# A change to a kernel

A Trainium2 kernel in raw Bass. Each change is traced through the code before it is run; then its result is given, and at the end why.

## The inputs

From the reference program:

~~~python
kernel_name = 'mk_conv_seq_d4_conv_nhwc384_r4_cfc780'
~~~

The reference program's inputs, by name, type and shape:

~~~text
x: float32 [16, 56, 56, 96]
L0_conv_mask_matrix: float32 [1024, 1, 49, 49]
L0_conv_norm1_scale: float32 [96]
L0_conv_norm1_bias: float32 [96]
L0_conv_qkv_w: float32 [96, 288]
L0_conv_qkv_b: float32 [288]
L0_conv_rel_bias_table: float32 [169, 12]
L0_conv_proj_w: float32 [96, 96]
L0_conv_proj_b: float32 [96]
L0_conv_norm2_scale: float32 [96]
L0_conv_norm2_bias: float32 [96]
L0_conv_mlp_w1: float32 [96, 384]
L0_conv_mlp_b1: float32 [384]
L0_conv_mlp_w2: float32 [384, 96]
L0_conv_mlp_b2: float32 [96]
L1_conv_norm1_w: float32 [96]
L1_conv_norm1_b: float32 [96]
L1_conv_qkv_w: float32 [96, 288]
L1_conv_qkv_b: float32 [288]
L1_conv_rel_bias_table: float32 [169, 12]
L1_conv_proj_w: float32 [96, 96]
L1_conv_proj_b: float32 [96]
L1_conv_norm2_w: float32 [96]
L1_conv_norm2_b: float32 [96]
L1_conv_mlp_w1: float32 [96, 384]
L1_conv_mlp_b1: float32 [384]
L1_conv_mlp_w2: float32 [384, 96]
L1_conv_mlp_b2: float32 [96]
L2_conv_norm1_w: float32 [96]
L2_conv_norm1_b: float32 [96]
L2_conv_qkv_w: float32 [288, 96]
L2_conv_qkv_b: float32 [288]
L2_conv_rel_bias_table: float32 [169, 12]
L2_conv_proj_w: float32 [96, 96]
L2_conv_proj_b: float32 [96]
L2_conv_norm2_w: float32 [96]
L2_conv_norm2_b: float32 [96]
L2_conv_fc1_w: float32 [384, 96]
L2_conv_fc1_b: float32 [384]
L2_conv_fc2_w: float32 [96, 384]
L2_conv_fc2_b: float32 [96]
L3_conv_ln1_g: float32 [96]
L3_conv_ln1_b: float32 [96]
L3_conv_qkv_w: float32 [96, 288]
L3_conv_qkv_b: float32 [288]
L3_conv_proj_w: float32 [96, 96]
L3_conv_proj_b: float32 [96]
L3_conv_rpb_table: float32 [169, 4]
L3_conv_ln2_g: float32 [96]
L3_conv_ln2_b: float32 [96]
L3_conv_fc1_w: float32 [96, 384]
L3_conv_fc1_b: float32 [384]
L3_conv_ln3_g: float32 [384]
L3_conv_ln3_b: float32 [384]
L3_conv_fc2_w: float32 [384, 96]
L3_conv_fc2_b: float32 [96]
~~~

## The kernel

This version passes the check below. Parts that the changes do not touch are left out, as marked.

~~~python
import numpy as np
import concourse.bass as bass
from concourse import mybir
from contextlib import ExitStack
F32 = mybir.dt.float32
ALU = mybir.AluOpType
ACT = mybir.ActivationFunctionType
AX = mybir.AxisListType
B, H, W, C = 16, 56, 56, 96
WS, SHIFT = 7, 3
N = WS * WS
NWR = H // WS
PAIRS_IMG = NWR * NWR // 2
ROW2 = 64
TOK = ROW2 + WS * WS
PAIR = 2 * N
IMGS = 4
GROUPS = B // IMGS
NP = IMGS * PAIRS_IMG
QUAD = 4
NQ = NP // QUAD
HID = 4 * C
HC = HID // 128
LAYERS = 4
EPS = 1e-5
HEADS = [12, 12, 12, 4]
KEYROW = 4 * N
TABLE = 2 * WS - 1
P = 128
# ... lines 30 to 44 left out
class Unit:
    def __init__(self, index, count, offset=0, pairs=0, pair_count=None):
        self.base, self.count, self.offset = index, count, offset
        self.pairs, self.pair_count = pairs, pair_count
        self.static = isinstance(index, int)
    def __add__(self, d):
        return Unit(self.base, self.count, self.offset + d, self.pairs, self.pair_count)
    def __sub__(self, d):
        return self + -d
    def pair(self, d):
        return Unit(self.pairs, self.pair_count, self.offset * QUAD + d)
    @property
    def index(self):
        return self.base + self.offset
    @property
    def done(self):
        return self.count + self.offset + 1
def constants():
# ... lines 63 to 84 left out
def build(nc, d, x_in, out):
    ctx = ExitStack()
    with ctx:
        def sb(name, shape):
            return ctx.enter_context(nc.sbuf_tensor(name, shape, F32))
        def sem(name):
            return ctx.enter_context(nc.semaphore(name))
        x = sb("x", [PAIR, 2 * NP, C])
        mask0 = sb("mask0", [TOK, 2, QUAD, N])
        mv = sb("mv", [PAIR, NP, 2])
        rstd = sb("rstd", [PAIR, NP])
        vpe = sb("vpe", [PAIR, NP])
        neghalf = sb("neghalf", [PAIR, QUAD])
        eps = sb("eps", [PAIR, QUAD])
        bst = sb("bst", [PAIR, 2, QUAD, 6])
        agg = sb("agg", [PAIR, 2, QUAD, 2])
        isum = sb("isum", [PAIR, IMGS])
        imean = sb("imean", [PAIR, IMGS])
        ident = sb("ident", [P, P])
        kmask = sb("kmask", [C, 2, 4])
        vmask = sb("vmask", [2 * N, 64])
        vones = sb("vones", [2 * N, 2])
# ... lines 107 to 114 left out
        bias = [sb(f"bias{l}", [P, 1 if l == 0 else 4, HEADS[l] * N]) for l in range(LAYERS)]
        xn = sb("xn", [PAIR, QUAD, C])
        hT = sb("hT", [C + 1, QUAD, 2, 2, N])
        QT = sb("QT", [C, 2, QUAD, PAIR])
        room = sb("room", [P, 2 * QUAD * 2 * KEYROW])
        S = sb("S", [TOK, 2, 12 * N])
        mx = sb("mx", [TOK, 2, 12])
        PT = sb("PT", [PAIR, 2, 6, 2, N])
        Vroom = sb("Vroom", [PAIR, 2 * QUAD * 2 * 108])
        rec = sb("rec", [TOK, QUAD * 12])
        Ot = sb("Ot", [TOK, QUAD, C])
        OT = sb("OT", [C + 1, QUAD, PAIR])
# ... lines 127 to 129 left out
        G = sb("G", [P, 2, HC, QUAD * PAIR])
# ... lines 131 to 135 left out
        Vbd = Vroom[:, :].rearrange("p (s j w t n) -> p s j w t n", s=2, j=QUAD, w=2, t=6)
        Vbd3 = Vroom[:, 0:2 * QUAD * 2 * 100].rearrange("p (s j w t n) -> p s j w t n", s=2, j=QUAD, w=2, t=2)
        mask4 = G[:, 0, 0, 0:4 * N].rearrange("p (a b) -> p a b", a=4)
        ps = ctx.enter_context(nc.psum_tensor("ps", [P, 8, 512], F32))
# ... lines 140 to 148 left out
        s_fin = sem("group_finished")
        a_xn, a_t1, a_ht, a_v0, a_v0e, a_k, a_ke, a_q, a_qe, a_v2, a_v2e = (sem(n) for n in (
            "xn_ready", "xnT_done", "hT_ready", "v_first_done", "v_first_ready", "k_done", "k_ready",
            "q_done", "q_ready", "v_second_done", "v_second_ready"))
        a_mb, a_sc, a_bi, a_mx, a_sub, a_exp, a_pt, a_pte = (sem(n) for n in (
            "bias_masked", "scores_done", "biased", "max_ready", "sub_ready", "exp_ready", "PT_done", "PT_ready"))
        a_pv, a_rec, a_o, a_ot, a_ote, a_y, a_res = (sem(n) for n in (
            "pv_done", "recip_ready", "o_ready", "OT_done", "OT_ready", "y_done", "residual_done"))
        s_mask = [sem("mask_even_loaded"), sem("mask_odd_loaded")]
        s_ones = sem("output_pads_set")
        s_stand = sem("waits_held")
        (x_bn, x_agg, x_mv), (a_bn, a_agg, a_mv), (m_bn, m_agg, m_mv) = (
            [sem(f"{when}_{what}") for what in ("bn_stats_done", "bn_aggr_done", "mean_var_kept")]
            for when in ("load", "attention", "mlp"))
        s_chain = sem("norm_chain")
        s_nm = sem("norm_mean_ready")
        s_avg = sem("average_done")
        s_pow = sem("image_rstd_ready")
        s_ve = sem("token_var_eps_ready")
        s_rstd = sem("token_rstd_ready")
        m_xn, m_c2, m_t, m_h, m_w1, m_g, m_w2, m_res = (sem(n) for n in (
            "mlp_xn_ready", "mlp_bias_added", "mlp_xnT_done", "mlp_hT_ready", "mlp_w1_done",
            "mlp_gelu_ready", "mlp_w2_done", "mlp_residual_done"))
        l_w1, l_g, l_bn, l_mv, l_vp, l_pow, l_n, l_t, l_e = (sem(n) for n in (
            "ln3_w1_done", "ln3_gelu_ready", "ln3_bn_done", "ln3_mean_var", "ln3_var_eps", "ln3_rstd",
            "ln3_normed", "ln3_T_done", "ln3_T_ready"))
        block = ctx.enter_context(nc.Block())
        Sps = ps[0:TOK, 0:3, 0:KEYROW]
        PTps = ps[0:PAIR, 3:5, 0:3 * P].rearrange("p b (g q) -> p b g q", q=ROW2)
        O_BANK, Z_BANK, X_BANK = 5, 6, 7
# ... lines 179 to 183 left out
        LAYER_WAITS = LAYERS * NP
        LAYER_QUADS = LAYERS * NQ
        RSTD_PHASES = 2 * LAYERS - 2
        def quad_steps(eng, base, body, full=4):
            skew, unroll = 2, 2
            pbase = base * QUAD if isinstance(base, int) else eng.snap(base * QUAD)
            for i in range(-skew, full):
                body(Unit(0, base, i, 0, pbase), i, lambda d: 0 <= i + d < NQ)
            with eng.Fori(full, NQ - skew - unroll + 1, unroll) as r:
                n = eng.snap(base + r)
                r4 = eng.snap(r * QUAD)
                n4 = eng.snap(pbase + r4)
                nc.disable_value_cache = False
                for j in range(unroll):
                    body(Unit(r, n, j, r4, n4), j, lambda d: True)
                nc.disable_value_cache = True
            for i in range(NQ - skew, NQ + skew + 1):
                body(Unit(0, base, i, 0, pbase), i, lambda d: 0 <= i + d < NQ)
        def outputs_of(nh):
            width = 2 * (C // nh) + 2
            return ps[0:TOK, O_BANK, 0:QUAD * width * nh // 2].rearrange("p (j b n) -> p j b n", j=QUAD, n=width)
        def stand(eng):
            eng.sem_inc(s_stand, 1)
        def waits(eng):
            def wait(s, p):
                if not (p.static and p.index < 0):
                    eng.wait_ge(s, p.done)
            return wait
        def runs():
            A = NWR
# ... lines 214 to 242 left out
        def mask_quad(sp, g, q, slot):
            for w in range(2):
                src = bass.AP(d["L0_conv_mask_matrix"].tensor,
                              (g * NP + q * QUAD) * (2 * N * N) + w * N * N,
                              [[N, N], [2 * N * N, QUAD], [1, N]])
                sp.dma_start(mask0[ROW2 * w:ROW2 * w + N, slot, :, :], src).then_inc(s_mask[slot], 16)
        def mask_stream(sp, g):
            with sp.Fori(2, NQ, 2) as q:
                for j in range(2):
                    sp.wait_ge(a_mb, g * NP + q * QUAD + (j - 1) * QUAD)
                    mask_quad(sp, g, q + j, j)
        TOK_DMAS = len(list(runs()))
        LOADS = TOK_DMAS
        n_const = [0]
        def stage(l):
            return room[:, 12 * N * l:12 * N * l + HEADS[l] * N]
        def load_bias(eng, l, loaded):
            nh = HEADS[l]
            for r in range(WS):
                staged = stage(l)[WS * r:WS * (r + 1), :].rearrange("p (h a b) -> p h a b", h=nh, a=WS)
                for rk in range(WS):
                    src = bass.AP(d[names(l)["table"]].tensor, (r + rk) * TABLE,
                                  [[1, WS], [TABLE * TABLE, nh], [1, WS]])
                    eng.dma_start(staged[:, :, rk, :], src).then_inc(loaded, 16)
        @block.sync
        def _(sp):
            def load(dst, src):
                sp.dma_start(dst, src).then_inc(s_const, 16)
                n_const[0] += 16
# ... lines 272 to 279 left out
                def row(name):
                    return d[k[name]].rearrange("(a n) -> a n", a=1)
                def col(name):
                    return d[k[name]].rearrange("(n a) -> n a", a=1)
# ... lines 284 to 302 left out
            with sp.Fori(1, GROUPS) as g:
                tokens(sp, g, False, s_x)
                sp.wait_ge(a_mb, g * NP)
                for q in range(2):
                    mask_quad(sp, g, q, q)
# ... lines 308 to 321 left out
        def _(pool):
# ... lines 323 to 335 left out
            for l in range(LAYERS):
                pool.dma_start(stage(l)[ROW2:ROW2 + N, :], stage(l)[0:N, :]).then_inc(s_bsec, 16)
            with pool.Fori(0, GROUPS) as g:
                xb = pool.snap((g % 2) * NP, min_val=0, max_val=NP)
                for l in range(LAYERS):
                    base = pool.snap(g * LAYER_QUADS + l * NQ)
                    mbase = base
                    def norm(k):
                        if l == 0:
                            pool.wait_ge(s_nm, g * 2 + k + 1)
                            pool.tensor_tensor(rstd[:, 0:IMGS], vpe[:, 0:IMGS], neghalf[:, 0:IMGS],
                                               ALU.pow).then_inc(s_pow, 1)
                    def token_rstd(first, phase):
                        count = (g * RSTD_PHASES + phase) * NQ
                        count = count + first.index // QUAD if first.static else pool.snap(count + first.index // QUAD)
                        four = bass.ds(first.index, QUAD)
                        pool.tensor_tensor(rstd[:, four], mv[:, four, 1], eps[:, :], ALU.add).then_inc(s_ve, 1)
                        pool.wait_ge(s_ve, count + 1)
                        stand(pool)
                        pool.tensor_tensor(rstd[:, four], rstd[:, four], neghalf[:, :], ALU.pow).then_inc(s_rstd, 1)
                    norm(0)
                    wait = waits(pool)
                    n = HEADS[l] * N
                    def masked(quad, j, s):
                        if s == 0:
                            loaded = (g * NQ + quad.index - j % 2 + 2) * 16
                            pool.wait_ge(s_mask[j % 2], loaded if quad.static else pool.snap(loaded))
                        masks_of = mask0[:, j % 2, s, :].unsqueeze(1).to_broadcast([TOK, 12, N])
                        pool.tensor_tensor(masked_bias[:, s % 2, :, :],
                                           bias[0][0:TOK, 0, :].rearrange("p (h k) -> p h k", k=N), masks_of,
                                           ALU.add).then_inc(a_mb, 1)
                    def attend(i, j, on):
                        for s in range(QUAD):
                            if l == 0 and s < 3 and on(0):
                                masked(i, j, s + 1)
                            if l == 0 and s == 3 and on(1):
                                masked(i + 1, j + 1, 0)
                            if on(0):
                                wait(a_mx, i.pair(s))
                                v = S[:, s % 2, 0:n].rearrange("p (h k) -> p h k", k=N)
                                m = mx[:, s % 2, 0:HEADS[l]].unsqueeze(2).to_broadcast([TOK, HEADS[l], N])
                                pool.tensor_tensor(v, v, m, ALU.subtract).then_inc(a_sub, 1)
                            if s == 0 and l > 0 and on(-3):
                                wait(a_mv, i - 3)
                                token_rstd(Unit((i - 3).index * QUAD, None), 2 * l - 1)
                    quad_steps(pool, base, attend, 4)
                    norm(1)
                    mwait = waits(pool)
                    def mlp(i, j0, on):
                        s = j0 % 2
                        if on(1):
                            p = i + 1
                            mwait(m_xn, p)
                            v = x[:, bass.ds(xb + p.index * QUAD, QUAD), :]
# ... lines 390 to 394 left out
                        if l == LAYERS - 1 and on(0):
                            pool.wait_ge(l_vp, g * NQ + i.index + 1)
                            pool.tensor_tensor(r3[:, s, :], vp3[:, s, :], neghalf[:, 0:QUAD],
                                               ALU.pow).then_inc(l_pow, 1)
                    quad_steps(pool, mbase, mlp)
        @block.scalar
        def _(act):
            act.wait_ge(s_memset, 2)
            load_bias(act, 0, s_braw0)
            act.wait_ge(s_const, n_const[0])
            with act.Fori(0, GROUPS) as g:
                for l in range(LAYERS):
                    base = act.snap(g * LAYER_QUADS + l * NQ)
                    mbase = base
                    wait = waits(act)
                    nh = HEADS[l]
                    blocks = nh // 2
                    def attend(i, j, on):
                        o = (j + 1) % 2
                        kind = 0 if nh == 12 else 1
                        def key_slot(a):
                            return act.activation(
                                Kbd[:, o, :, :, a, :].rearrange("p j w n -> p (j w) n"),
                                Kps.rearrange("p (g n) -> p g n", n=N), ACT.Copy, scale=kmask[:, kind, a:a + 1])
                        for s in range(QUAD):
                            e = (s + 1) % 2
                            prior = i.pair(s - 1)
                            has_prior = on(-1) if s == 0 else on(0)
                            if has_prior:
                                wait(a_sub, prior)
                                act.activation(S[:, e, 0:nh * N], S[:, e, 0:nh * N], ACT.Exp).then_inc(a_exp, 1)
                            if s == 1 and on(1):
                                wait(a_k, i + 1)
                                key_slot(0)
                                wait(a_q, i + 1)
                                act.activation(QT[:, o, :, :].rearrange("p j n -> p (j n)"), XTps, ACT.Copy,
                                               scale=float(C // nh) ** -0.5).then_inc(a_qe, 1)
                            if s == 2 and on(1):
                                key_slot(2)
# ... lines 434 to 438 left out
                            if s == 3 and on(2):
                                wait(a_t1, i + 2)
                                act.activation(hT[0:C, :, :, :, :].rearrange("p j w a n -> p (j w) a n"),
                                               XTps.rearrange("p (g n) -> p g n", n=N).unsqueeze(2)
                                               .to_broadcast([C, 2 * QUAD, 2, N]), ACT.Identity, bias=gb[:, l, 1:2],
                                               scale=gb[:, l, 0:1]).then_inc(a_ht, 1)
                            if has_prior:
                                k = min(blocks, 3)
                                banks = blocks // k
                                wait(a_pt, prior)
                                act.activation(
                                    PT[:, e, 0:blocks, :, :].rearrange("p (b t) w n -> p b (t w) n", b=banks),
                                    PTps[:, 0:banks, 0:2 * k, 0:N], ACT.Copy).then_inc(a_pte, 1)
                            if s == 1 and on(1):
                                key_slot(1)
                            if s == 2 and on(1):
                                key_slot(3).then_inc(a_ke, 1)
                    quad_steps(act, base, attend, 4)
                    mwait = waits(act)
                    lbase = g * NQ
                    def mlp(i, j0, on):
                        s = j0 % 2
                        if on(1):
# ... lines 462 to 464 left out
                            act.activation(h4[0:C, t, :, :].rearrange("p a b -> p (a b)"),
                                           ps[0:C, t, 0:QUAD * PAIR], ACT.Identity,
                                           bias=gb[:, l, 3:4], scale=gb[:, l, 2:3]).then_inc(m_h, 1)
                        if on(0):
                            mwait(m_w1, i)
                            mwait(m_w2, i - 2)
                            func = ACT.Gelu_apprx_tanh if l == 0 else ACT.Gelu
                            act.activation(G[:, s, :, :], ps[:, 2:2 + HC, 0:QUAD * PAIR], func).then_inc(m_g, 1)
                    def mlp3(i, j0, on):
                        s = j0 % 2
                        if on(1):
                            p, t = i + 1, (s + 1) % 2
                            for j in range(QUAD):
                                act.wait_ge(l_w1, (lbase + p.index) * QUAD + j + 1)
                                if j == 0 and not (p.static and p.index < 2):
                                    act.wait_ge(l_t, lbase + p.index - 1)
                                act.activation(gl[:, t, j, :], ps[0:PAIR, 1 + j % 2, 0:HID],
                                               ACT.Gelu).then_inc(l_g, 1)
                        if on(0):
                            act.wait_ge(l_t, lbase + i.index + 1)
                            mwait(m_w2, i - 2)
                            for c in range(HC):
# ... lines 487 to 489 left out
                        if on(2):
# ... lines 491 to 493 left out
                            act.activation(h4[0:C, s, :, :].rearrange("p a b -> p (a b)"),
                                           ps[0:C, 0, 0:QUAD * PAIR], ACT.Identity,
                                           bias=gb[:, l, 3:4], scale=gb[:, l, 2:3]).then_inc(m_h, 1)
                    quad_steps(act, mbase, mlp3 if l == LAYERS - 1 else mlp)
        @block.tensor
        def _(pe):
            pe.wait_ge(s_const, n_const[0])
            with pe.Fori(0, GROUPS) as g:
                for l in range(LAYERS):
                    base = pe.snap(g * LAYER_QUADS + l * NQ)
                    mbase = base
                    wait = waits(pe)
                    nh = HEADS[l]
                    blocks = nh // 2
                    Ops = outputs_of(nh)
                    def busy(bank, times):
                        for _ in range(times):
                            pe.matmul(ps[:, bank, :], ident[:, :], w2[:, :, :, :].rearrange("p l c n -> p (l c n)")[:, 0:512], start=True, stop=True)
                    def norm0(k):
                        for n in range(2):
                            busy(0, 4)
                            pe.wait_ge(s_avg, g * 8 + 4 * k + 2 * n + 1)
                            pe.matmul(ps[0:PAIR, X_BANK, 0:IMGS], average[:, :], isum[:, :],
                                      start=True, stop=True).then_inc(s_avg, 1)
                    if l == 0:
                        norm0(0)
                    def attend(i, j, on):
                        t, o = j % 2, (j + 1) % 2
                        def project(dst, col, at):
                            return pe.matmul(dst.rearrange("p (g n) -> p g n", n=N), wqkv[:, l, col:col + C], at,
                                             start=True, stop=True)
                        def values(first):
                            for jj in range(2):
                                for w in range(2):
                                    twice = hT[:, first + jj, w, :, :].rearrange("p a n -> p (a n)")
                                    at = (2 * jj + w) * C
                                    last = pe.matmul(Vps[:, at:at + C], twice, wqkv[:, l, 2 * C:3 * C],
                                                     start=True, stop=True)
                            return last
                        tokens_of = hT[:, :, :, 0, :].rearrange("p j w n -> p (j w) n")
                        for s in range(QUAD):
# ... lines 535 to 544 left out
                                wait(a_bi, prior)
                                for k in range(3 if nh == 12 else 1):
                                    rows = slice(32 * k, 32 * (k + 1)) if nh == 12 else slice(0, C)
                                    for w in range(2):
                                        q = QT[rows, t, s, 0:ROW2] if w == 0 else QT[rows, t, s, N:PAIR]
                                        out = Sps[0:ROW2, k, :] if w == 0 else Sps[ROW2:TOK, k, :]
                                        last = pe.matmul(out, q, Kbd[rows, t, s, w, :, :].rearrange("p a n -> p (a n)"),
                                                         start=True, stop=True)
                                last.then_inc(a_sc, 1)
                            if s == 0 and on(-2):
                                wait(a_ote, i - 2)
                                for p in range(QUAD):
                                    last = pe.matmul(Yps[:, C * p:C * (p + 1)], OT[:, p, :], wp[:, l, :],
                                                     start=True, stop=True)
                                last.then_inc(a_y, 1)
                            if s == 0 and on(1):
                                wait(a_ht, i + 1)
                                values(0).then_inc(a_v0, 1)
                            if s == 1 and on(1):
                                wait(a_res, i - 2)
                                project(Kps, C, tokens_of).then_inc(a_k, 1)
                                wait(a_v0e, i + 1)
                                project(XTps, 0, tokens_of).then_inc(a_q, 1)
                            if s == 2 and on(1):
                                wait(a_qe, i + 1)
                                values(2).then_inc(a_v2, 1)
                            if s == 3 and on(-1):
                                wait(a_o, i - 1)
                                if on(1):
                                    wait(a_ke, i + 1)
# ... lines 575 to 577 left out
                            if s == 3 and on(2):
                                wait(a_xn, i + 2)
                                if on(1):
                                    wait(a_v2e, i + 1)
                                for p in range(QUAD):
                                    last = pe.transpose(XTps[:, PAIR * p:PAIR * (p + 1)], xn[:, p, :],
                                                        ident[0:PAIR, 0:PAIR])
                                last.then_inc(a_t1, 1)
                            if on(-1) if s == 0 else on(0):
                                wait(a_pte, before)
                                pe.transpose(ps[:, 3, 0:P], ident[:, :], ident[:, :])
                                wait(a_exp, prior)
                                for b in range(blocks):
                                    at = PTps[:, b // 3, 2 * (b % 3):2 * (b % 3) + 2, :]
                                    last = pe.transpose(at.rearrange("p w q -> p (w q)")[:, 0:TOK],
                                                        S[:, e, PAIR * b:PAIR * (b + 1)], ident[0:TOK, 0:TOK])
                                last.then_inc(a_pt, 1)
                            if on(-1) if s < 2 else on(0):
                                wait(a_pte, before)
                                p = (s + 2) % 4
                                if s == 2:
                                    wait(a_o, i - 1)
                                    wait(a_v0e, i)
                                if s == 0:
                                    wait(a_v2e, i - 1)
                                room_of = Vbd if nh == 12 else Vbd3
                                for b in range(blocks):
                                    for w in range(2):
                                        last = pe.matmul(Ops[ROW2 * w:ROW2 * w + N, p, b, :], PT[:, s % 2, b, w, :],
                                                         room_of[:, o if s < 2 else t, p, w, b, :],
                                                         start=True, stop=True)
                                if s == 1:
                                    last.then_inc(a_pv, 1)
                    quad_steps(pe, base, attend, 4)
                    if l == 0:
                        norm0(1)
                    mwait = waits(pe)
                    lbase = g * NQ
                    def second(p, t):
                        mwait(m_g, p)
                        mwait(m_res, p - 2)
                        for j in range(QUAD):
                            for c in range(HC):
                                last = pe.matmul(ps[0:PAIR, 6 + t, C * j:C * (j + 1)],
                                                 G[:, t, c, PAIR * j:PAIR * (j + 1)], w2[:, l, c, :],
                                                 start=(c == 0), stop=(c == HC - 1))
                        last.then_inc(m_w2, 1)
                    def first(p, t, bank):
                        mwait(m_xn, p)
                        for j in range(QUAD):
                            last = pe.transpose(ps[0:C, bank, PAIR * j:PAIR * (j + 1)], xn4[:, t, j, :], ident[0:PAIR, 0:PAIR])
                        last.then_inc(m_t, 1)
# ... lines 630 to 648 left out
                    def mlp3(i, j0, on):
                        s = j0 % 2
                        o = (s + 1) % 2
                        if on(1):
                            p = i + 1
                            mwait(m_h, p)
                            for j in range(QUAD):
                                k = (lbase + p.index) * QUAD + j
                                if not (p.static and p.index * QUAD + j < 2):
                                    pe.wait_ge(l_g, k - 1)
                                last = pe.matmul(ps[0:PAIR, 1 + j % 2, 0:HID], h4[:, o, j, :], w1[:, l, :],
                                                 start=True, stop=True).then_inc(l_w1, 1)
                            pe.wait_ge(l_w1, (lbase + p.index + 1) * QUAD)
                            pe.sem_inc(m_w1, 1)
                        if on(0):
                            pe.wait_ge(l_n, lbase + i.index + 1)
                            mwait(m_g, i - 1)
                            for j in range(QUAD):
# ... lines 667 to 677 left out
        def _(dve):
# ... lines 679 to 697 left out
            dve.wait_ge(s_tab, LAYERS)
            def stats(u, half, at, n, t, bn):
                stand(dve)
                for j in range(n):
                    last = dve.bn_stats(bst[:, t, j, :], x[:, half + (at + j), :])
                last.then_inc(bn, 1)
            def aggregate(u, n, t, bn, ag):
                dve.wait_ge(bn, u.done)
                stand(dve)
                for j in range(n):
                    last = dve.bn_aggr(agg[:, t, j, :], bst[:, t, j, :])
                last.then_inc(ag, 1)
            def keep(u, at, n, t, ag, kept):
                dve.wait_ge(ag, u.done)
                dve.tensor_copy(mv[:, bass.ds(at, n), :], agg[:, t, 0:n, :]).then_inc(kept, 1)
            def all_stats(u, half, at, n, t, bn, ag, kept):
                stats(u, half, at, n, t, bn)
                aggregate(u, n, t, bn, ag)
                keep(u, at, n, t, ag, kept)
            dve.wait_ge(s_x, 16 * LOADS)
            def load_stats(i, j, on):
                if on(0):
                    stats(i, 0, i.index * QUAD, QUAD, j % 2, x_bn)
                if on(-1):
                    aggregate(i - 1, QUAD, (j + 1) % 2, x_bn, x_agg)
                    keep(i - 1, (i - 1).index * QUAD, QUAD, (j + 1) % 2, x_agg, x_mv)
            quad_steps(dve, 0, load_stats, 2)
            with dve.Fori(0, GROUPS) as g:
                xb = dve.snap((g % 2) * NP, min_val=0, max_val=NP)
                next_xb = dve.snap(((g + 1) % 2) * NP, min_val=0, max_val=NP)
                for l in range(LAYERS):
                    base = dve.snap(g * LAYER_QUADS + l * NQ)
                    mbase = base
                    wait = waits(dve)
                    nh = HEADS[l]
                    kind = 0 if nh == 12 else 1
                    blocks = nh // 2
                    n = nh * N
                    dh = C // nh
                    def norm(k):
                        if l > 0:
                            dve.wait_ge(s_rstd, (g * RSTD_PHASES + 2 * l - 1 + k) * NQ)
                            stand(dve)
                            return
                        if k:
                            dve.wait_ge(a_mv, base + NQ)
                        else:
                            dve.wait_ge(x_mv, (g + 1) * NQ)
                        done = g * 2 + k
                        chain = g * 8 + 4 * k
                        means = mv[:, :, 0].rearrange("p (i a) -> p i a", i=IMGS)
                        dev = vpe[:, :].rearrange("p (i a) -> p i a", i=IMGS)
                        imb = imean[:, :].unsqueeze(2).to_broadcast([PAIR, IMGS, PAIRS_IMG])
                        ch = g * 12 + 6 * k
                        dve.reduce_sum(isum[:, :], means, axis=AX.X).then_inc(s_avg, 1)
                        dve.wait_ge(s_avg, chain + 2)
                        dve.tensor_copy(imean[:, :], ps[0:PAIR, X_BANK, 0:IMGS]).then_inc(s_chain, 1)
                        dve.wait_ge(s_chain, ch + 1)
                        dve.tensor_tensor(dev, means, imb, ALU.subtract).then_inc(s_chain, 1)
                        dve.wait_ge(s_chain, ch + 2)
                        dve.tensor_tensor(vpe[:, :], vpe[:, :], vpe[:, :], ALU.mult).then_inc(s_chain, 1)
                        dve.wait_ge(s_chain, ch + 3)
                        dve.tensor_tensor(vpe[:, :], vpe[:, :], mv[:, :, 1], ALU.add).then_inc(s_chain, 1)
                        dve.wait_ge(s_chain, ch + 4)
                        dve.reduce_sum(isum[:, :], dev, axis=AX.X).then_inc(s_avg, 1)
                        dve.wait_ge(s_avg, chain + 4)
                        dve.tensor_scalar(vpe[:, 0:IMGS], ps[0:PAIR, X_BANK, 0:IMGS], EPS, None, ALU.add).then_inc(s_nm, 1)
                        dve.tensor_copy(means, imb).then_inc(s_chain, 1)
                        dve.wait_ge(s_pow, done + 1)
                        dve.tensor_copy(dev, rstd[:, 0:IMGS].unsqueeze(2).to_broadcast([PAIR, IMGS, PAIRS_IMG])
                                        ).then_inc(s_chain, 1)
                        dve.wait_ge(s_chain, ch + 6)
                        stand(dve)
                    scale = vpe if l == 0 else rstd
                    def normed(dst, p):
                        return dve.tensor_scalar(dst, x[:, xb + p, :], mv[:, p, 0:1], scale[:, bass.ds(p, 1)],
                                                 ALU.subtract, ALU.mult)
                    norm(0)
                    Ops = outputs_of(nh)
                    if l in (0, 3):
                        ones = Vbd if nh == 12 else Vbd3
                        dve.tensor_copy(ones[:, :, :, :, :, 2 * dh:2 * dh + 2].rearrange("p s j w t n -> p (s j w t) n"),
# ... lines 780 to 783 left out
                    def attend(i, j, on):
                        t, o = j % 2, (j + 1) % 2
                        def values(first):
                            return dve.tensor_tensor(
                                vb[:, o, first:first + 2, :, :, 0:2 * dh].rearrange("p j w t n -> p (j w t) n"),
                                Vps.rearrange("p (t n) -> p t n", n=2 * dh),
                                vm.unsqueeze(1).to_broadcast([PAIR, 4 * blocks, 2 * dh]), ALU.mult)
                        if l > 0 and on(0):
                            low = 2 * ((i.index % NWR + 1) // NWR)
                            if not i.static:
                                low = dve.snap(low, min_val=0, max_val=2)
                        for s in range(QUAD):
                            e = s % 2
                            if s == 2 and on(-1):
                                wait(a_pv, i - 1)
                                dve.reciprocal(rec[:, 0:QUAD * nh].rearrange("p (t a) -> p t a", a=2),
                                               Ops[:, :, :, 2 * dh:2 * dh + 2].rearrange("p j t a -> p (j t) a")
                                               ).then_inc(a_rec, 1)
                                wait(a_rec, i - 1)
                                dve.tensor_tensor(
                                    Ot[:, :, :].rearrange("p j (t a n) -> p (j t) a n", t=blocks, a=2),
                                    Ops[:, :, :, 0:2 * dh].rearrange("p j t (a n) -> p (j t) a n", a=2),
                                    rec[:, 0:QUAD * nh].rearrange("p (t a) -> p t a", a=2).unsqueeze(3)
                                    .to_broadcast([TOK, QUAD * blocks, 2, dh]), ALU.mult).then_inc(a_o, 1)
                            if on(0):
                                u = i.pair(s)
                                if l == 0:
                                    b = masked_bias[:, e, :, :].rearrange("p h k -> p (h k)")
                                    dve.wait_ge(a_mb, g * NP + u.index + 1)
                                    if not i.static:
                                        stand(dve)
                                else:
                                    b = bias[l][0:TOK, bass.ds(low, 2), :][:, s // 3, :]
                                dst, scores = S[:, e, 0:n], Sps[:, 0, :]
                                if nh == 12:
                                    b, dst, scores = (b.rearrange("p (g n) -> p g n", g=3),
                                                      dst.rearrange("p (g n) -> p g n", g=3), Sps)
                                wait(a_sc, u)
                                dve.tensor_tensor(dst, scores, b, ALU.add).then_inc(a_bi, 1)
                                wait(a_bi, u)
                                dve.reduce_max(mx[:, e, 0:nh], S[:, e, 0:n].rearrange("p (h k) -> p h k", k=N),
                                               axis=AX.X).then_inc(a_mx, 1)
                            if s == 0 and on(-2):
                                wait(a_y, i - 2)
                                v = x[:, bass.ds(xb + (i - 2).index * QUAD, QUAD), :]
                                dve.tensor_tensor(v, Yps.rearrange("p (a c) -> p a c", c=C), v,
                                                  ALU.add).then_inc(a_res, 1)
                            if s == 0 and on(1):
                                wait(a_v0, i + 1)
                                values(0).then_inc(a_v0e, 1)
                            if s == 1 and on(2):
                                if on(1):
                                    wait(a_t1, i + 1)
                                for p in range(QUAD):
                                    last = normed(xn[:, p, :], (i + 2).index * QUAD + p)
                                last.then_inc(a_xn, 1)
                            if s == 2 and on(1):
                                wait(a_v2, i + 1)
                                values(2).then_inc(a_v2e, 1)
                            if s == 3 and on(-2):
                                wait(a_res, i - 2)
                                all_stats(i - 2, xb, (i - 2).index * QUAD, QUAD, t, a_bn, a_agg, a_mv)
                    quad_steps(dve, base, attend, 4)
                    norm(1)
                    mwait = waits(dve)
                    lbase = dve.snap(g * NQ)
                    last_layer = l == LAYERS - 1
                    if last_layer:
                        dve.wait_ge(s_next, g + 1)
                        stand(dve)
                    next_count = dve.snap((g + 1) * NQ)
                    def mlp(i, j0, on):
# ... lines 856 to 869 left out
                        if last_layer and on(1):
# ... lines 871 to 880 left out
                            dve.wait_ge(l_mv, lbase + p.index + 1)
                            dve.tensor_scalar(vp3[:, o, :], mv3[:, o, :, 1], EPS, None, ALU.add).then_inc(l_vp, 1)
                        if last_layer and on(0):
                            u = Unit(0, next_count, i.index) if i.static else Unit(
# ... lines 885 to 896 left out
                    quad_steps(dve, mbase, mlp)
                dve.wait_ge(m_res, (g + 1) * (LAYERS * NQ))
                for s in (m_bn, m_agg, m_mv):
                    dve.sem_inc(s, NQ)
                dve.sem_inc(s_fin, 1)
_CONST = constants()
def kernel(**inputs):
# ... lines 904 to 907 left out
    def give(name, a):
        a = np.ascontiguousarray(a)
        arrays[name + "_dram"] = a
        d[name] = nc.dram_tensor(name + "_dram", a.shape, mybir.dt.from_np(a.dtype), kind="ExternalInput").ap()
# ... lines 912 to 921 left out
    out = nc.dram_tensor("out_0_dram", (B, H, W, C), F32, kind="ExternalOutput").ap()
# ... lines 923 to 926 left out
~~~

## The check

Each version is built for the chip and then run in the instruction-level simulator with its race detector on. The run must end, and the outputs must be finite and agree with the reference within bounds. A version can fail by a data race, a semaphore race, a deadlock, NaN or inf, wrong values, a read of memory that it has not written, or a refusal by the build. The simulator fills memory that was never written with NaN and refuses most reads of bytes that still belong to an earlier tile. The race detector takes semaphore waits and drains, with what follows from them, as order. Queue order serves between TensorE's matmuls and transposes, except in the row-tile case below; on another engine it does not order a compute instruction's write after an earlier compute instruction's read, whatever the distance. It also counts as data races, when nothing orders them, two engines on one PSUM bank and 32-partition quadrant, reads included; two matmuls from different row tiles of one tiling mode into one bank and quadrant; and two Pool instructions in which different Q7 cores both read or both write the same 16 partitions, the cores being counted from each operand's start partition. A wait on an engine's compute instruction covers its earlier compute instructions. Most reads of SBUF or PSUM bytes last written under another tensor's name are refused, padding included.

## Change 1, to the kernel above

~~~diff
--- before.py
+++ after.py
@@ -94,6 +94,7 @@
         mv = sb("mv", [PAIR, NP, 2])
         rstd = sb("rstd", [PAIR, NP])
         vpe = sb("vpe", [PAIR, NP])
+        nmr = sb("nmr", [PAIR, NP])
         neghalf = sb("neghalf", [PAIR, QUAD])
         eps = sb("eps", [PAIR, QUAD])
         bst = sb("bst", [PAIR, 2, QUAD, 6])
@@ -155,6 +156,7 @@
         a_pv, a_rec, a_o, a_ot, a_ote, a_y, a_res = (sem(n) for n in (
             "pv_done", "recip_ready", "o_ready", "OT_done", "OT_ready", "y_done", "residual_done"))
         s_mask = [sem("mask_even_loaded"), sem("mask_odd_loaded")]
+        a_xc = sem("xn_centred")
         s_ones = sem("output_pads_set")
         s_stand = sem("waits_held")
         (x_bn, x_agg, x_mv), (a_bn, a_agg, a_mv), (m_bn, m_agg, m_mv) = (
@@ -164,6 +166,7 @@
         s_nm = sem("norm_mean_ready")
         s_avg = sem("average_done")
         s_pow = sem("image_rstd_ready")
+        s_nmr = sem("image_shift_ready")
         s_ve = sem("token_var_eps_ready")
         s_rstd = sem("token_rstd_ready")
         m_xn, m_c2, m_t, m_h, m_w1, m_g, m_w2, m_res = (sem(n) for n in (
@@ -375,9 +378,29 @@
                                 v = S[:, s % 2, 0:n].rearrange("p (h k) -> p h k", k=N)
                                 m = mx[:, s % 2, 0:HEADS[l]].unsqueeze(2).to_broadcast([TOK, HEADS[l], N])
                                 pool.tensor_tensor(v, v, m, ALU.subtract).then_inc(a_sub, 1)
-                            if s == 0 and l > 0 and on(-3):
-                                wait(a_mv, i - 3)
-                                token_rstd(Unit((i - 3).index * QUAD, None), 2 * l - 1)
+                            if s == 0 and on(-3):
+                                done = i - 3
+                                wait(a_agg, done)
+                                pool.tensor_copy(mv[:, bass.ds(done.index * QUAD, QUAD), :],
+                                                 agg[:, (j + 1) % 2, :, :]).then_inc(a_mv, 1)
+                                if l > 0:
+                                    wait(a_mv, done)
+                                    token_rstd(Unit(done.index * QUAD, None), 2 * l - 1)
+                            if s == 1 and l > 0 and on(2):
+                                ahead = i + 2
+                                four = bass.ds(ahead.index * QUAD, QUAD)
+                                known = (g * RSTD_PHASES + 2 * l - 2) * NQ + ahead.index + 1
+                                pool.wait_ge(s_rstd, known if i.static else pool.snap(known))
+                                if on(1):
+                                    wait(a_t1, i + 1)
+                                pool.tensor_tensor(xn[:, :, :], x[:, bass.ds(xb + ahead.index * QUAD, QUAD), :],
+                                                   mv[:, four, 0:1].to_broadcast([PAIR, QUAD, C]),
+                                                   ALU.subtract).then_inc(a_xc, 1)
+                            if s == 2 and l > 0 and on(2):
+                                wait(a_xc, i + 2)
+                                pool.tensor_tensor(xn[:, :, :], xn[:, :, :],
+                                                   rstd[:, bass.ds((i + 2).index * QUAD, QUAD)].unsqueeze(2)
+                                                   .to_broadcast([PAIR, QUAD, C]), ALU.mult).then_inc(a_xn, 1)
                     quad_steps(pool, base, attend, 4)
                     norm(1)
                     mwait = waits(pool)
@@ -403,6 +426,7 @@
             load_bias(act, 0, s_braw0)
             act.wait_ge(s_const, n_const[0])
             with act.Fori(0, GROUPS) as g:
+                xb = act.snap((g % 2) * NP, min_val=0, max_val=NP)
                 for l in range(LAYERS):
                     base = act.snap(g * LAYER_QUADS + l * NQ)
                     mbase = base
@@ -417,6 +441,16 @@
                                 Kbd[:, o, :, :, a, :].rearrange("p j w n -> p (j w) n"),
                                 Kps.rearrange("p (g n) -> p g n", n=N), ACT.Copy, scale=kmask[:, kind, a:a + 1])
                         for s in range(QUAD):
+                            if l == 0 and s == 0 and on(2):
+                                ahead = i + 2
+                                act.wait_ge(s_nmr, g + 1)
+                                if not i.static:
+                                    stand(act)
+                                if on(1):
+                                    wait(a_t1, i + 1)
+                                at = bass.ds(ahead.index * QUAD, 1)
+                                act.activation(xn[:, :, :], x[:, bass.ds(xb + ahead.index * QUAD, QUAD), :],
+                                               ACT.Identity, bias=nmr[:, at], scale=vpe[:, at]).then_inc(a_xn, 1)
                             e = (s + 1) % 2
                             prior = i.pair(s - 1)
                             has_prior = on(-1) if s == 0 else on(0)
@@ -551,6 +585,22 @@
                                         last = pe.matmul(out, q, Kbd[rows, t, s, w, :, :].rearrange("p a n -> p (a n)"),
                                                          start=True, stop=True)
                                 last.then_inc(a_sc, 1)
+                            if on(-1) if s < 2 else on(0):
+                                wait(a_pte, before)
+                                p = (s + 2) % 4
+                                if s == 2:
+                                    wait(a_o, i - 1)
+                                    wait(a_v0e, i)
+                                if s == 0:
+                                    wait(a_v2e, i - 1)
+                                room_of = Vbd if nh == 12 else Vbd3
+                                for b in range(blocks):
+                                    for w in range(2):
+                                        last = pe.matmul(Ops[ROW2 * w:ROW2 * w + N, p, b, :], PT[:, s % 2, b, w, :],
+                                                         room_of[:, o if s < 2 else t, p, w, b, :],
+                                                         start=True, stop=True)
+                                if s == 1:
+                                    last.then_inc(a_pv, 1)
                             if s == 0 and on(-2):
                                 wait(a_ote, i - 2)
                                 for p in range(QUAD):
@@ -592,22 +642,6 @@
                                     last = pe.transpose(at.rearrange("p w q -> p (w q)")[:, 0:TOK],
                                                         S[:, e, PAIR * b:PAIR * (b + 1)], ident[0:TOK, 0:TOK])
                                 last.then_inc(a_pt, 1)
-                            if on(-1) if s < 2 else on(0):
-                                wait(a_pte, before)
-                                p = (s + 2) % 4
-                                if s == 2:
-                                    wait(a_o, i - 1)
-                                    wait(a_v0e, i)
-                                if s == 0:
-                                    wait(a_v2e, i - 1)
-                                room_of = Vbd if nh == 12 else Vbd3
-                                for b in range(blocks):
-                                    for w in range(2):
-                                        last = pe.matmul(Ops[ROW2 * w:ROW2 * w + N, p, b, :], PT[:, s % 2, b, w, :],
-                                                         room_of[:, o if s < 2 else t, p, w, b, :],
-                                                         start=True, stop=True)
-                                if s == 1:
-                                    last.then_inc(a_pv, 1)
                     quad_steps(pe, base, attend, 4)
                     if l == 0:
                         norm0(1)
@@ -736,8 +770,9 @@
                     dh = C // nh
                     def norm(k):
                         if l > 0:
-                            dve.wait_ge(s_rstd, (g * RSTD_PHASES + 2 * l - 1 + k) * NQ)
-                            stand(dve)
+                            if k:
+                                dve.wait_ge(s_rstd, (g * RSTD_PHASES + 2 * l) * NQ)
+                                stand(dve)
                             return
                         if k:
                             dve.wait_ge(a_mv, base + NQ)
@@ -767,6 +802,9 @@
                         dve.tensor_copy(dev, rstd[:, 0:IMGS].unsqueeze(2).to_broadcast([PAIR, IMGS, PAIRS_IMG])
                                         ).then_inc(s_chain, 1)
                         dve.wait_ge(s_chain, ch + 6)
+                        if k == 0:
+                            dve.scalar_tensor_tensor(nmr[:, :], mv[:, :, 0], -1.0, vpe[:, :], ALU.mult,
+                                                     ALU.mult).then_inc(s_nmr, 1)
                         stand(dve)
                     scale = vpe if l == 0 else rstd
                     def normed(dst, p):
@@ -794,17 +832,6 @@
                                 low = dve.snap(low, min_val=0, max_val=2)
                         for s in range(QUAD):
                             e = s % 2
-                            if s == 2 and on(-1):
-                                wait(a_pv, i - 1)
-                                dve.reciprocal(rec[:, 0:QUAD * nh].rearrange("p (t a) -> p t a", a=2),
-                                               Ops[:, :, :, 2 * dh:2 * dh + 2].rearrange("p j t a -> p (j t) a")
-                                               ).then_inc(a_rec, 1)
-                                wait(a_rec, i - 1)
-                                dve.tensor_tensor(
-                                    Ot[:, :, :].rearrange("p j (t a n) -> p (j t) a n", t=blocks, a=2),
-                                    Ops[:, :, :, 0:2 * dh].rearrange("p j t (a n) -> p (j t) a n", a=2),
-                                    rec[:, 0:QUAD * nh].rearrange("p (t a) -> p t a", a=2).unsqueeze(3)
-                                    .to_broadcast([TOK, QUAD * blocks, 2, dh]), ALU.mult).then_inc(a_o, 1)
                             if on(0):
                                 u = i.pair(s)
                                 if l == 0:
@@ -823,6 +850,17 @@
                                 wait(a_bi, u)
                                 dve.reduce_max(mx[:, e, 0:nh], S[:, e, 0:n].rearrange("p (h k) -> p h k", k=N),
                                                axis=AX.X).then_inc(a_mx, 1)
+                            if s == 1 and on(-1):
+                                wait(a_pv, i - 1)
+                                dve.reciprocal(rec[:, 0:QUAD * nh].rearrange("p (t a) -> p t a", a=2),
+                                               Ops[:, :, :, 2 * dh:2 * dh + 2].rearrange("p j t a -> p (j t) a")
+                                               ).then_inc(a_rec, 1)
+                                wait(a_rec, i - 1)
+                                dve.tensor_tensor(
+                                    Ot[:, :, :].rearrange("p j (t a n) -> p (j t) a n", t=blocks, a=2),
+                                    Ops[:, :, :, 0:2 * dh].rearrange("p j t (a n) -> p (j t) a n", a=2),
+                                    rec[:, 0:QUAD * nh].rearrange("p (t a) -> p t a", a=2).unsqueeze(3)
+                                    .to_broadcast([TOK, QUAD * blocks, 2, dh]), ALU.mult).then_inc(a_o, 1)
                             if s == 0 and on(-2):
                                 wait(a_y, i - 2)
                                 v = x[:, bass.ds(xb + (i - 2).index * QUAD, QUAD), :]
@@ -831,18 +869,15 @@
                             if s == 0 and on(1):
                                 wait(a_v0, i + 1)
                                 values(0).then_inc(a_v0e, 1)
-                            if s == 1 and on(2):
-                                if on(1):
-                                    wait(a_t1, i + 1)
-                                for p in range(QUAD):
-                                    last = normed(xn[:, p, :], (i + 2).index * QUAD + p)
-                                last.then_inc(a_xn, 1)
                             if s == 2 and on(1):
                                 wait(a_v2, i + 1)
                                 values(2).then_inc(a_v2e, 1)
                             if s == 3 and on(-2):
                                 wait(a_res, i - 2)
-                                all_stats(i - 2, xb, (i - 2).index * QUAD, QUAD, t, a_bn, a_agg, a_mv)
+                                if not (i.static and i.index < 4):
+                                    wait(a_mv, i - 4)
+                                stats(i - 2, xb, (i - 2).index * QUAD, QUAD, t, a_bn)
+                                aggregate(i - 2, QUAD, t, a_bn, a_agg)
                     quad_steps(dve, base, attend, 4)
                     norm(1)
                     mwait = waits(dve)
~~~

### Trace

1. The hunks, in order.
 - New tile `nmr` [98,128], 512 B per partition. New semaphores `a_xc`, `s_nmr`.
 - Pool `attend`: copies `agg` to `mv` (increments `a_mv`) for quad i-3, then `token_rstd`. For l>0 it builds `xn` in two steps (`a_xc`, `a_xn`).
 - ACT: gains `xb`. At l==0, s==0 it builds `xn` for quad i+2 with `bias=nmr`, `scale=vpe`.
 - PE: the PV block (bank 5, `a_pv`) moves up behind the scores.
 - DVE: `norm(0)` loses its `s_rstd` wait for l>0. `nmr` is computed at k==0.
 - DVE: the reciprocal/`Ot` block moves from the start of s==2 to s==1, after the max. The `normed` build of `xn` goes, and `keep` is replaced by a wait on `a_mv`.

2. Is one bias column right for four pairs at l==0? PAIRS_IMG is 8*8//2 = 32, so a quad (4 pairs, aligned) lies in one image. `dve.tensor_copy(means, imb)` and the copy into `dev` spread one image value over all its columns. Then nmr = -mean*rstd, and Identity gives x*rstd - mean*rstd. The values agree with the old subtract-multiply to fp32 rounding.

3. Who writes `nmr` and `vpe` before ACT reads? The chain counts imean 1, subtract 2, square 3, add 4, means 5, dev 6. `dve.wait_ge(s_chain, ch + 6)` precedes the `scalar_tensor_tensor`, which has all inputs in SBUF from partition 0. It increments `s_nmr`; ACT waits g+1. The wait also covers the earlier writes of `vpe` and the loaded x. The next `vpe` write is in norm(1), behind `dve.wait_ge(a_mv, base + NQ)`, which follows every `a_xn` through `a_y`, `a_res` and `a_agg`. Closed.

4. Slots of `agg`. DVE at iteration i aggregates quad i-2 into slot j%2. Pool at iteration i handles quad i-3, which DVE did one iteration earlier, in slot (j+1)%2: the same slot. At i=3 it is quad 0, slot 0, matching DVE at i=2. At i=34 it is quad 31, slot 1, matching i=33. `quad_steps` runs -2..3, the loop 4..29, then 30..34, so all 32 quads are copied.

5. Reuse of `agg` and `bst`. DVE at i=4 writes slot 0 again and first waits `a_mv` for quad 0 (base+1). Pool incremented that after `wait(a_agg, done)`, so both the aggregate's read of `bst` and Pool's read of `agg` are finished. For i=2 and 3 the guard skips the wait; the slots' former user is then the previous MLP or the load phase. At l==0, norm(0) waits `x_mv`. For l>0 that wait was removed, so the question is whether the MLP's `keep`, which reads `agg` on DVE, is ordered before the aggregate at i=2.

6. Continuing: Pool's MLP `token_rstd` lies in partly omitted lines of `mlp`. The passing code's norm(0) required all NQ `s_rstd` increments of phase 2l-2, so Pool has issued them before its next attention. Each reads `mv`, so it follows the kept statistics. DVE at i=-1 waits `a_v0` for quad 0, behind `a_ht`, `a_t1` and Pool's `a_xn`, all after those. The same path orders bank 7's new transposes after the old MLP reads. No race follows from the removal.

7. Counts of `s_rstd`. Attention l uses phase 2l-1, MLP l phase 2l, six per group. Pool's `known` is (6g+2l-2)*32 + quad + 1, exactly the increment of the pow for that quad. norm(1) waits (6g+2l)*32, the end of phase 2l-1; for l=3, 6g+6. Both match.

8. Pool hazards. The centring increments `a_xc` and the multiply waits for it, so `xn` is ordered in place. `mv` is read by the centring and rewritten five iterations later, with the `a_xc` wait between. `rstd` is read by the multiply; the later overwrite sits behind `a_t1`, which PE raises after waiting `a_xn`. `token_rstd` reads `mv` after `wait(a_mv, done)`. All operands are SBUF, starting at partition 0, so the same cores own the same partitions. The broadcast shapes [98,4,1] to [98,4,96] fit.

9. `xn` overwrite: ACT and Pool both wait `a_t1` for quad i+1 before writing quad i+2. At i=-2 `on(1)` is false; then `s_nmr` or `s_rstd` stands after the former layer's reads. `a_xn` gets increments from ACT in layer 0 and from Pool later. ACT's last one reaches PE and, through the whole layer, Pool's first, so no wait can be met by a stray increment.

10. PV move. PV at step s reads pair s-2 and waits `a_pte` for `before`; its defining line is omitted, but the later transposes use the same name. At s=0 it waits pair (i-1,2), produced by ACT in the former iteration's s=3. At s=1 it waits (i-1,3), whose transposes PE issued at s=0. At s=2 it waits (i,0), from s=1. None needs anything PE now issues later. PT slot reuse: pair q's slot was read by PV at step q, and `a_pt` for q comes at step q+1.

11. DVE at s=1 waits `a_pv` for i-1, raised by PE at s=1 directly after the scores that DVE has already consumed. PE at s=2 waits `a_o` before writing bank 5 again, so DVE's read and PE's write there do not overlap. `Ot`: the transposes of quad i-2 were issued at s=3 of i-1, before this `a_pv`. `rec`: its old read precedes `a_o`, which PE waited before the PV that leads here. Closed.

12. Deadlock. For l>0 PE at s=3 needs Pool's `a_xn`, from Pool s=2, which needs `a_mx` of pair 2 and `a_agg` of i-3 (DVE, iteration i-1). DVE there needs `a_mv` of i-5 (Pool, iteration i-2). At l==0 ACT's s=0 wait on `a_t1(i+1)` was already met at its own s=3 of i-1. All edges point backwards.

13. ACT operands: [98,1] pointers for scale and bias are legal by the Trainium skill's ScalarE page. Indices reach column 124 of 128. SBUF grows by 512 B, with several tiles omitted, so no total can be formed.

14. Weighing: no fault was found. The riskiest access is DVE's `agg`/`bst` rewrite at i=2 after the removed norm wait, closed by Pool's in-order phase before `a_xn` and DVE's `wait(a_v0, i + 1)`. What remains is omitted lines and builder limits. The forecast is that the version passes.

Verdict before the run: it passes the check (chance of passing: 80 in 100).

### Result

The version deadlocked.

~~~text
DeadlockException: Deadlock detected!
simulate(): machine quiescent with 24 timeline(s) still parked — deadlock:
  Core 0: PL waits for an instruction of its own.
  The program has branches, so an instruction said to be still to come may never run.
  Core 0: PL is stuck at I-11292 (TensorTensor, kernel.py:401
~~~

## Trying a fix

The message says that Pool is stuck at line 401, a TensorTensor, waiting for an instruction of Pool itself; it is cut after that line number. Counted from the hunk header, line 401 is the multiply of `xn` behind `wait(a_xc, i + 2)`. `wait` asks for `p.done`, whose base is `g * LAYER_QUADS + l * NQ`: in group 0, layer 1, quad 0 it asks for 33. The centring that increments `a_xc` runs only for `l > 0`, so the count is then 1, and the next centring stands behind the blocked multiply. The change's new semaphore set this off. The repair must supply layer 0's 32 counts in every group. One `sem_inc` on Pool does that without another register and leaves the wait alone; `a_xn`, `a_mv` and `a_agg` already count every layer.

~~~diff
--- before.py
+++ after.py
@@ -402,4 +402,6 @@
                                                    rstd[:, bass.ds((i + 2).index * QUAD, QUAD)].unsqueeze(2)
                                                    .to_broadcast([PAIR, QUAD, C]), ALU.mult).then_inc(a_xn, 1)
+                    if l == 0:
+                        pool.sem_inc(a_xc, NQ)
                     quad_steps(pool, base, attend, 4)
                     norm(1)
~~~

With 32 counts in layer 0 and 32 in each later layer, `a_xc` grows by 128 per group, as `base` does, so quad 0 of layer 1 finds 33. The increment of the next group follows Pool's last `a_xc` wait, which counted everything before it, so no semaphore race should arise. The pattern copies `dve.sem_inc(s, NQ)`. Layers 1 to 3 have not run yet with the Pool-built `xn` and may hide a second fault. Chance of passing: 82 in 100.

The patched version passed the check.

The run confirms that layer 0's missing counts caused the deadlock, and that layers 1 to 3 hid no second fault from the check; the patched version was not run on a chip. The patch cures the fault: `pool.sem_inc(a_xc, NQ)` brings the total level with what `wait` asks for. It adds no wait and takes back no part of the change. That the repair "must supply" the counts was too strict: the multiply could instead wait for a count over layers 1 to 3 alone, with arithmetic of its own, as `known` has for `s_rstd`.

## Why change 1 failed

`wait` is cumulative: `p.done` is `count + offset + 1` over every layer and group, so a semaphore passed to it needs one increment per quad (per pair, where a pair is passed) in each layer, or a substitute for them. Before the change DVE built `xn` and raised `a_xn` in every layer, with no intermediate count. A chip would hang as well (not run): the Trainium skill's page on debugging hangs lists an unsatisfiable semaphore wait as a usual cause.

The trace in hindsight. Step 8 left out the deciding check. It closed the pair with "The centring increments `a_xc` and the multiply waits for it" and never computed the awaited value. Step 7 had recounted `s_rstd`, whose `known` carries its own phase arithmetic. Step 9 had seen that `a_xn` is raised by ACT in layer 0 and by Pool later, so its total runs through all four layers; the same question put to `a_xc` finds no producer in layer 0.

Step 12 failed. It traced the l>0 cycle through `a_xn`, `a_mx` and `a_agg` but left out `a_xc`, so "All edges point backwards" did not hold. Step 14 then named the `agg`/`bst` rewrite as the riskiest access and forecast a pass.

To carry over. For a new semaphore waited on through a cumulative per-layer count, compute the first awaited value, in the first group and again in the next, and compare each with the increments made by then, especially where the increment stands under a condition such as `l > 0`.
